# A change to a kernel

A Trainium2 kernel in Tile for eight cores. Each change is traced through the code before it is run; then its result is given, and at the end why.

## The inputs

From the reference program:

~~~python
kernel_name = 'mk_seq_postln_d1_jaxref_r8_65ff3b'
~~~

The reference program's inputs, by name, type and shape, before any split over the cores:

~~~text
L0_attn_hidden_states: bfloat16 [2, 1024, 128]
L0_attn_Wq: bfloat16 [128, 128]
L0_attn_bq: bfloat16 [128]
L0_attn_Wk: bfloat16 [128, 128]
L0_attn_bk: bfloat16 [128]
L0_attn_Wv: bfloat16 [128, 128]
L0_attn_bv: bfloat16 [128]
L0_ffn_ln1_g: bfloat16 [128]
L0_ffn_ln1_b: bfloat16 [128]
L0_ffn_ln2_g: bfloat16 [128]
L0_ffn_ln2_b: bfloat16 [128]
L0_ffn_wq: bfloat16 [128, 128]
L0_ffn_bq: bfloat16 [128]
L0_ffn_wk: bfloat16 [128, 128]
L0_ffn_bk: bfloat16 [128]
L0_ffn_wv: bfloat16 [128, 128]
L0_ffn_bv: bfloat16 [128]
L0_ffn_wo: bfloat16 [128, 128]
L0_ffn_bo: bfloat16 [128]
L0_ffn_gate_w: bfloat16 [128, 8]
L0_ffn_gate_b: bfloat16 [8]
L0_ffn_w1: bfloat16 [8, 128, 512]
L0_ffn_b1: bfloat16 [8, 512]
L0_ffn_w2: bfloat16 [8, 512, 128]
L0_ffn_b2: bfloat16 [8, 128]
~~~

## The kernel

This version passes the check below. Parts that the changes do not touch are left out, as marked.

~~~python
import contextlib
import math
import concourse.bass as bass
from concourse import mybir
BF = mybir.dt.bfloat16
F16 = mybir.dt.float16
F32 = mybir.dt.float32
I32 = mybir.dt.int32
U32 = mybir.dt.uint32
ACT = mybir.ActivationFunctionType
OP = mybir.AluOpType
AX = mybir.AxisListType
ENG = mybir.EngineType
EPS = 1e-5
SCALE = 1.0 / math.sqrt(8.0)
SHIFT2 = 50.0
FW = (130, 128)
ROWS, COVER = 2, 2
ACT_E = ((5, 6, 7), (1, 2, 4, 6, 7))
SUM_LO, SUM_HI = 1e-26, 1e30
GOOD = 8.0 * 128 * 64
def input_shard_spec():
    return {"L0_attn_hidden_states": ("core_a", None, None)}
def redo_with_row_max(tc, ins, out, w, j4, b4):
# ... lines 25 to 32 left out
    ):
        f32 = lambda shape, name: cp.tile(shape, F32, name="r_" + name)
        tmp = lambda shape, name: wp.tile(shape, F32, tag=name, name="r_" + name)
        mm = lambda: psM.tile([128, 512], F32, tag="m", name="r_m")
        every = f32([128, 8, 256], "every")
        mine = f32([128, 256], "mine")
        fin_all = cp.tile([128, 8, 256], BF, name="r_finall")
        fin = cp.tile([128, 256], BF, name="r_fin")
# ... lines 41 to 74 left out
        WT = cp.tile([128, 3, 128], BF, name="r_WT")
        XT = cp.tile([128, 1024], BF, name="r_XT")
        KT, V, Qm = f32([128, 1024], "KT"), f32([128, 8, 128], "V"), f32([128, 2, 16, 128], "Qm")
        pt = psT.tile([128, 2048], BF, tag="t", name="r_t")
# ... lines 79 to 83 left out
        pt = psT.tile([128, 2048], BF, tag="t", name="r_t")
# ... lines 85 to 87 left out
        def queries(t, wq, bias, src):
            p = mm()
            nc.tensor.matmul(p[:, 0:128], wq, src, start=True, stop=True)
            q = tmp([128, 128], "q")
            nc.vector.tensor_scalar(q[:], p[:, 0:128], bias, None, op0=OP.add)
            for h in range(16):
                nc.vector.tensor_scalar(Qm[:, t, h, :], q[:], hm[:, h : h + 1], None, op0=OP.mult)
        def attend(t, mask):
            o = tmp([128, 128], "o")
            for h in range(16):
                s = psS.tile([128, 1024], F32, tag="s", name="r_s")
# ... lines 99 to 117 left out
                ptr = psT.tile([128, 1024], F32, tag="t", name="r_tf")
# ... lines 119 to 132 left out
        def normalise(dst, y):
            st, mv, rs = tmp([128, 6], "st"), tmp([128, 2], "mv"), tmp([128, 1], "rs")
            nc.vector.bn_stats(st[:], y)
            nc.vector.bn_aggr(mv[:], st[:])
            nc.scalar.activation(rs[:], mv[:, 1:2], ACT.Ln, bias=eps[:])
            nc.scalar.activation(rs[:], rs[:], ACT.Exp, scale=-0.5)
            nc.vector.tensor_scalar(dst, y, mv[:, 0:1], rs[:], op0=OP.subtract, op1=OP.mult)
        def transposed(src):
            p = mm()
            nc.tensor.transpose(p[:, 0:128], src, idf[:])
            return p
        res = cp.tile([128, 2, 128], BF, name="r_res")
# ... lines 145 to 177 left out
        ) as cc:
# ... lines 179 to 205 left out
            for t in range(2):
# ... lines 207 to 223 left out
                ix = wp.tile([128, 8], U32, tag="ix", name="r_ix")
# ... lines 225 to 266 left out
def kernel(tc, ins, outs):
    out = outs[0]
    with tc.sbuf_pool(name="const", bufs=1) as cp:
        flag, kept = main_pass(tc, ins, out, cp)
        with tc.If(flag):
            redo_with_row_max(tc, ins, out, kept, kept["j4"], kept["b4"])
def main_pass(tc, ins, out, cp):
    nc = tc.nc
    A = lambda n: ins["L0_attn_" + n]
    Fn = lambda n: ins["L0_ffn_" + n]
    x2 = A("hidden_states")[0, :, :]
    AD = F16
# ... lines 279 to 284 left out
    ):
        spool = contextlib.ExitStack()
        psS = spool.enter_context(tc.psum_pool(name="psS", bufs=2))
        every = [cp.tile([128, 8, 128], AD, name=f"every{t}") for t in range(2)]
        fin_all = [cp.tile([128, 8, FW[t]], BF, name=f"fin{t}") for t in range(2)]
        mine = [cp.tile([128, 128], AD, name=f"mine{t}") for t in range(2)]
        fin = [cp.tile([128, FW[t]], BF, name=f"fmine{t}") for t in range(2)]
        xg = cp.tile([128, 8, 128], BF, name="xg")
        xsrc = x2.rearrange("(p c) f -> p c f", c=8)
        wqkv = cp.tile([128, 3, 128], BF, name="wqkv")
        colb = cp.tile([128, 9], BF, name="colb")
        col = lambda i, ap: nc.sync.dma_start(out=colb[:, i : i + 1], in_=ap[:].unsqueeze(1))
        ident = cp.tile([128, 128], BF, name="ident")
# ... lines 298 to 308 left out
        hm = cp.tile([128, 16], AD, name="hm")
# ... lines 310 to 319 left out
        warm = cp.tile([128, 512], BF, name="warm")
        nc.vector.memset(warm[:], 0.0)
        pid = nc.partition_id()
        pw = psS.tile([128, 1024], F32, tag="S", name="pw")
        def keep_pe(k, tile=pw, n=512):
            for _ in range(k):
                nc.tensor.matmul(tile[:, 0:n], warm[:, 0:128], warm[:, 0:n], start=True, stop=True)
# ... lines 327 to 329 left out
        xb = cp.tile([128, 2, 128], BF, name="xb")
        nc.sync.dma_start(out=xb[:, 0, :], in_=x2[bass.ds(j4 * 192 + 128, 128), :])
        bvb = cp.tile([128, 128], BF, name="bvb")
# ... lines 333 to 342 left out
        w2x = cp.tile([128, 4, 128], BF, name="w2x")
# ... lines 344 to 350 left out
        bob = cp.tile([128, 128], BF, name="bob")
# ... lines 352 to 354 left out
        gw = cp.tile([128, 8], BF, name="gw")
        nc.sync.dma_start(out=gw[:], in_=Fn("gate_w")[:, :])
        gb = cp.tile([128, 8], BF, name="gb")
        nc.sync.dma_start(out=gb[:], in_=Fn("gate_b")[:].unsqueeze(0).broadcast_to([128, 8]))
        b2s = cp.tile([8, 128], BF, name="b2s")
        nc.sync.dma_start(out=b2s[:], in_=Fn("b2")[:, :])
        vt = cp.tile([32, 128], BF, name="vt")
        nc.sync.dma_start(out=vt[:], in_=Fn("b1").rearrange("e (c f) -> (e c) f", f=128))
        w1s = cp.tile([128, 8, 512], BF, name="w1s")
        w2s = cp.tile([128, 32, 128], BF, name="w2s")
        def load_experts():
            nc.vector.tensor_copy(w1s[:, 0, 0:1], mine[1][:, 0:1])
            nc.sync.dma_start(out=w1s[:], in_=Fn("w1").rearrange("e h f -> h e f"))
        def load_experts2():
            nc.vector.tensor_copy(w2s[:, 0, 0:1], every[0][:, 0, 0:1])
            nc.sync.dma_start(out=w2s[:], in_=Fn("w2").rearrange("e (c f) h -> f (e c) h", f=128))
        V1 = cp.tile([128, 12, 16, 9], BF, name="V1")
        V2 = cp.tile([128, 8, 16, 9], BF, name="V2")
# ... lines 373 to 375 left out
        hm4 = cp.tile([128, 4], F32, name="hm4")
        bqm = cp.tile([128, 4], F32, name="bqm")
        HM4 = cp.tile([128, 4, 128], AD, name="HM4")
        nc.vector.tensor_reduce(out=hm4[:], in_=hm[:].rearrange("p (r a) -> p a r", a=4), op=OP.add, axis=AX.X)
        nc.vector.tensor_copy(HM4[:], hm4[:].unsqueeze(2).broadcast_to([128, 4, 128]))
        VEC = cp.tile([128, 9], F32, name="VEC")
        nc.gpsimd.tensor_copy(VEC[:, 0:1], colb[:, 0:1])
        nc.gpsimd.tensor_tensor(out=bqm[:], in0=hm4[:], in1=colb[:, 0:1].broadcast_to([128, 4]), op=OP.mult)
        HM = cp.tile([128, 16, 128], AD, name="HM")
# ... lines 385 to 387 left out
        ones = cp.tile([128, 1], BF, name="ones")
        nc.gpsimd.memset(ones[:], 1.0)
        nc.gpsimd.memset(fin[0][:, 128:130], 0.0)
        iota = cp.tile([128, 8], U32, name="iota")
        nc.gpsimd.iota(iota[:], pattern=[[1, 8]], base=0, channel_multiplier=0)
        ident16 = cp.tile([128, 128], AD, name="ident16")
        nc.gpsimd.tensor_copy(ident16[:], ident[:])
        identf = cp.tile([128, 128], F32, name="identf")
        nc.gpsimd.tensor_copy(identf[:], ident[:])
        mhalf = cp.tile([128, 1], F32, name="mhalf")
        nc.gpsimd.memset(mhalf[:], -0.5)
        epst = cp.tile([128, 1], F32, name="epst")
        nc.gpsimd.memset(epst[:], EPS)
        WT = cp.tile([128, 3, 128], BF, name="WT")
        XT = cp.tile([128, 1088], BF, name="XT")
        KT = cp.tile([128, 1088], AD, name="KT")
        KC = cp.tile([128, 128], AD, name="KC")
        XY = cp.tile([128, 128], BF, name="XY")
        Qs = cp.tile([128, 256], AD, name="Qs")
        KW = cp.tile([128, 320], AD, name="KW")
        Qm4 = cp.tile([128, 4, 128], AD, name="Qm4")
        Qm = cp.tile([128, 2, 16, 128], AD, name="Qm")
        blk = lambda T: T[:, 64:1088].rearrange("p (b k) -> p b k", k=64)
        XTv = XT[:, 64:1088].rearrange("k (p c) -> k c p", c=8)
        pts = [
            psO.tile([128, 1024], BF, tag="O", name="pt0"),
            psO.tile([128, 1024], BF, tag="O", name="pt1"),
            psS.tile([128, 2048], BF, tag="S", name="pt2"),
            psM.tile([128, 1024], BF, tag="m", name="pt3"),
        ]
        ptw = psM.tile([128, 1024], BF, tag="m", name="ptw")
        def xtr(c):
            off = c % 2 * 128
            nc.tensor.transpose(pts[c // 2][:, off : off + 128], xg[:, c, :], ident[:])
        def unpack(g):
            copy = (nc.vector.tensor_copy, nc.scalar.copy)[g % 2]
            copy(XTv[:, 2 * g : 2 * g + 2, :], pts[g][:, 0:256].rearrange("k (c p) -> k c p", p=128))
        def wtr(i, tile, off):
            nc.tensor.transpose(tile[:, off : off + 128], wqkv[:, i, :], ident[:])
# ... lines 427 to 440 left out
        def mask_heads(dst, q, h0, h1):
            nc.vector.tensor_tensor(
                out=dst[:, h0:h1, :], in0=q.unsqueeze(1).broadcast_to([128, h1 - h0, 128]), in1=HM[:, h0:h1, :],
                op=OP.mult,
            )
        pkc = psM.tile([128, 512], F32, tag="m", name="pkc")
# ... lines 447 to 449 left out
        pqa = psO.tile([128, 512], F32, tag="O", name="pqa")
        nc.tensor.matmul(pqa[:, 0:128], WT[:, 0, :], qwin(128), start=True, stop=True)
        pq = psM.tile([128, 512], F32, tag="m", name="pq")
        nc.tensor.matmul(pq[:, 0:192], WT[:, 0, :], qwin(192), start=True, stop=True)
        pkw = psO.tile([128, 512], F32, tag="O", name="pkw")
# ... lines 455 to 471 left out
        ptv = psM.tile([128, 1024], BF, tag="m", name="ptwv")
# ... lines 473 to 476 left out
        def kfull(i):
            pk = psM.tile([128, 512], F32, tag="m", name="pkf")
            parts = (((256, 512),), ((768, 256), (128, 128)))[i]
            off = 0
            evac = []
            for lo, n in parts:
                nc.tensor.matmul(pk[:, off : off + n], WT[:, 1, :], XT[:, lo : lo + n], start=True, stop=True)
                evac.append((KT[:, lo : lo + n], pk[:, off : off + n]))
                off += n
            return lambda: [nc.vector.tensor_copy(*e) for e in evac]
        r4 = lambda ap: ap.rearrange("p (c h d) -> p c h d", h=16, d=8)
        win = lambda T, blk0: T[:, bass.ds(j4 * 192 + 128 + 64 * blk0, 128)]
        def key_cols(T, c):
            if c < 8:
                return T[:, c * 128 : c * 128 + 128]
            if c == 9:
                return XY[:]
            return win(T, {8: 1, 10: 3}[c])
        def vproj(chunks, s0, pool, tag):
            n = len(chunks)
            pv = pool.tile([128, 512], F32, tag=tag, name="pv")
            for i, c in enumerate(chunks):
                nc.tensor.matmul(pv[:, i * 128 : i * 128 + 128], key_cols(XT, c), WT[:, 2, :], start=True, stop=True)
            return pv
        def vA():
            pv = vproj([0, 8, 9], 0, psM, "m")
            nc.vector.tensor_copy(V1[:, 0, :, 0:8], pv[:, 0:128].rearrange("p (h d) -> p h d", d=8))
            nc.vector.tensor_copy(V1[:, 8:10, :, 0:8], r4(pv[:, 128:384]))
        def qB():
            pq = psM.tile([128, 512], F32, tag="m", name="pqg")
            for i, (lo, hi, st) in enumerate(((0, 16, 15), (1, 15, 13))):
                nc.tensor.matmul(
                    pq[:, i * 32 : i * 32 + 32], WT[:, 0, :],
                    blk(XT).rearrange("k b (p c) -> k b p c", c=4)[:, lo:hi:st, :, bass.ds(j4, 1)], start=True, stop=True,
                )
            nc.vector.tensor_scalar(Qs[:, 192:256], pq[:, 0:64], bq1, None, op0=OP.add)
            mask_heads(Qm[:, 1], Qs[:, 128:256], 0, 8)
            mask_heads(Qm[:, 1], Qs[:, 128:256], 8, 16)
        def vB(chunks):
            pv = vproj(chunks, 0, psM, "m")
            if chunks[-1] == 10:
                nc.vector.tensor_copy(V1[:, 10, :, 0:8], pv[:, 384:512].rearrange("p (h d) -> p h d", d=8))
                nc.gpsimd.tensor_copy(V1[64:128, 11, :, 0:8], V1[64:128, 8, :, 0:8])
                chunks = chunks[:-1]
            n = len(chunks)
            nc.vector.tensor_copy(V1[:, chunks[0] : chunks[0] + n, :, 0:8], r4(pv[:, 0 : n * 128]))
        xbv = cp.tile([128, 2, 128], F32, name="xbv")
        def resid():
            nc.gpsimd.tensor_tensor(
                out=xbv[:], in0=xb[:], in1=bvb[:].unsqueeze(1).broadcast_to([128, 2, 128]), op=OP.add
            )
        bvc = cp.tile([128, 128], BF, name="bvc")
        def vecs():
            nc.gpsimd.tensor_copy(VEC[:, 1:9], colb[:, 1:9])
            nc.gpsimd.tensor_copy(bvc[:], VEC[:, 8:9].broadcast_to([128, 128]))
        chk = cp.tile([128, 4, 16], F32, name="chk")
        def safe_count():
            cl = wp.tile([128, 4, 16], F32, tag="cl", name="cl")
            nc.gpsimd.tensor_scalar(cl[:], chk[:], SUM_LO, SUM_HI, op0=OP.max, op1=OP.min)
            nc.vector.tensor_tensor(out=cl[:], in0=cl[:], in1=chk[:], op=OP.is_equal)
            with nc.allow_low_precision("a count up to 64"):
                nc.vector.tensor_reduce(out=fin[0][:, 128:129], in_=cl[:], op=OP.add, axis=AX.XY)
        def all_safe():
            pc = psM.tile([128, 512], F32, tag="m", name="pc")
            nc.tensor.matmul(pc[0:1, 0:8], ones[:], fin_all[0][:, :, 128], start=True, stop=True)
            tot = cp.tile([1, 1], F32, name="tot")
            nc.vector.tensor_reduce(out=tot[:], in_=pc[0:1, 0:8], op=OP.add, axis=AX.X)
            bad = cp.tile([1, 1], I32, name="bad")
            nc.vector.tensor_scalar(bad[:], tot[:], GOOD, None, op0=OP.not_equal)
            return nc.values_load(bad[:], min_val=0, max_val=1, skip_runtime_bounds_check_because="a comparison result")
# ... lines 547 to 550 left out
        ) as cc:
            class Job:
                def __init__(self, pair, KQ, O, V, shift, fix, tot, sset):
                    self.pair, self.KQ, self.O, self.V = pair, KQ, O, V
                    self.shift, self.fix, self.tot, self.sset = shift, fix, tot, sset
                def S(self):
                    self.s = psS.tile([128, 1024], F32, tag="S", name="S")
# ... lines 558 to 578 left out
                def E(self):
                    self.p = pp.tile([128, 1024], BF, tag="P", name="P")
                    w = self.width
                    nc.scalar.activation(self.p[:, 0:w], self.s[:, 0:w], ACT.Exp, bias=self.shift, scale=SCALE)
                def F(self):
                    return any([self.fix(self.p, off, nq, vc, hs) for (off, nq, vc, q0, hs) in self.pieces])
# ... lines 585 to 628 left out
            def fixB(P, off, nq, vc, hs):
                if vc == 7:
                    v = P[:, off : off + 256].rearrange("p (h q) -> p h q", h=4)
                    nc.gpsimd.memset(v[:, :, 32:48], 0.0)
                return vc == 7
            def rstd(var, name, scale=None, act=False):
                rs = wp.tile([128, 1], F32, tag="rs" + name, name="rs")
# ... lines 636 to 639 left out
                ve = wp.tile([128, 1], F32, tag="ve" + name, name="ve")
# ... lines 641 to 646 left out
            def stats(y):
                st = wp.tile([128, 6], F32, tag="st", name="st")
                nc.vector.bn_stats(st[:], y)
                mv = wp.tile([128, 2], F32, tag="mv", name="mv")
                nc.vector.bn_aggr(mv[:], st[:])
                return mv[:, 0:1], mv[:, 1:2]
            def normed(O, k, dst):
                rec = wp.tile([128, 16], F32, tag="rec", name="rec")
                nc.vector.reciprocal(rec[:], O[:, 0:16, 8])
                nc.vector.tensor_tensor(
                    out=dst.rearrange("p (h d) -> p h d", d=8), in0=O[:, 0:16, 0:8],
                    in1=rec[:].unsqueeze(2).broadcast_to([128, 16, 8]), op=OP.mult,
                )
                nc.vector.tensor_copy(chk[:, k, :], O[:, 0:16, 8])
            og = cp.tile([128, 16, 9], F32, name="og")
            nc.gpsimd.memset(og[:], 0.0)
            def take_diag():
                for a in range(4):
                    nc.vector.tensor_copy(
                        og[64:96, a:16:4, :], OT["1", 1][32 * a : 32 * a + 32, 16 + a : 32 : 4, :]
                    )
            x1 = cp.tile([128, 2, 128], F32, name="x1")
            Q2m = cp.tile([128, 2, 16, 128], AD, name="Q2m")
            K2T = cp.tile([128, 2, 512], AD, name="K2T")
            class Fin1:
                def __init__(self, t):
                    self.t = t
                def a(self, O, spare=None):
                    t = self.t
                    self.y = y = wp.tile([128, 128], F32, tag="y", name="y")
                    if t == 1:
                        osum = wp.tile([128, 16, 9], F32, tag="osum", name="osum")
                        nc.vector.tensor_tensor(out=osum[:], in0=O[:, 0:16, :], in1=og[:], op=OP.add)
                        O = osum
                    normed(O, t, y[:])
                    nc.vector.tensor_tensor(out=y[:], in0=y[:], in1=xbv[:, t, :], op=OP.add)
                    self.m, self.v = stats(y[:])
                    rs = rstd(self.v, "a", 1.0 + EPS)
                    if spare:
                        spare()
                    self.z = wp.tile([128, 128], AD, tag="z", name="z")
                    nc.vector.tensor_scalar(self.z[:], y[:], self.m, rs[:], op0=OP.subtract, op1=OP.mult)
                def b(self):
                    t = self.t
                    pz = psM.tile([128, 1024], AD, tag="m", name="pz")
                    nc.tensor.transpose(pz[:, 0:128], self.z[:], ident16[:])
                    nc.vector.tensor_scalar(mine[t][:], pz[:, 0:128], g1, b1l, op0=OP.mult, op1=OP.add)
                    inc = cc.remote_dma_broadcast_einops(
                        every[t][:], mine[t][:], remote_sem=cc.sems[t], repeat="R p f -> S p R f"
                    )
                    cc.wait_inc(cc.sems[t], inc, acquire=[every[t][:]])
                def c(self):
                    t = self.t
                    pq = psM.tile([128, 512], F32, tag="m", name="pq2")
                    nc.tensor.matmul(pq[:, 0:128], w2x[:, 0, :], mine[t][:], start=True, stop=True)
                    q2 = wp.tile([128, 128], AD, tag="q2", name="q2")
                    nc.vector.tensor_scalar(q2[:], pq[:, 0:128], bq2, None, op0=OP.add)
                    mask_heads(Q2m[:, t], q2[:], 0, 8)
                    mask_heads(Q2m[:, t], q2[:], 8, 16)
                def x1a(self):
                    self.rs1 = rstd(self.v, "b")
                def x1b(self):
                    nc.vector.tensor_scalar(
                        x1[:, self.t, :], self.y[:], self.m, self.rs1[:], op0=OP.subtract, op1=OP.mult
                    )
                def d(self):
                    t = self.t
                    pk = psM.tile([128, 512], F32, tag="m", name="pk3")
                    nc.tensor.matmul(pk[:], w2x[:, 1, :], every[t][:, bass.ds(b4, 4), :], start=True, stop=True)
                    nc.vector.tensor_copy(K2T[:, t, 0:128], pk[:, 0:128])
                    nc.vector.tensor_copy(K2T[:, t, 128:512], pk[:, 128:512])
                def e(self):
                    self.e1()
                    self.e2()
                def e1(self):
                    t = self.t
                    self.pv = pv = psM.tile([128, 512], F32, tag="m", name="pv3")
                    for s in range(4):
                        nc.tensor.matmul(
                            pv[:, s * 128 : s * 128 + 128], every[t][:, bass.ds(b4 + s, 1), :], w2x[:, 2, :],
                            start=True, stop=True,
                        )
                def e2(self):
                    t = self.t
                    nc.vector.tensor_copy(V2[:, 4 * t : 4 * t + 4, :, 0:8], r4(self.pv[:]))
            bo2 = cp.tile([128, 128], F32, name="bo2")
            B1C = cp.tile([128, 32], F32, name="B1C")
            NB1 = cp.tile([128, 32], F32, name="NB1")
            B1b = cp.tile([128, 32], BF, name="B1b")
            bw = cp.tile([128, 8], AD, name="bw")
            b2f = [cp.tile([128, 128], AD, name=f"b2f{t}") for t in range(2)]
            esel = cp.tile([128, 8, 128], AD, name="esel")
            ohT = cp.tile([128, 128], AD, name="ohT")
            dvsel = [cp.tile([8, 1], F32, name=f"dvsel{t}") for t in range(2)]
            def expert_consts():
                for t in range(2):
                    nc.gpsimd.memset(b2f[t][:], 0.0)
                nc.gpsimd.memset(ohT[:], 0.0)
                nc.gpsimd.tensor_copy(esel[:], ident16[:, 0:8].unsqueeze(2).broadcast_to([128, 8, 128]))
                for t in range(2):
                    nc.gpsimd.memset(dvsel[t][:], 1.0)
                    for e in ACT_E[t]:
                        nc.gpsimd.affine_select(
                            out=dvsel[t][:], in_=dvsel[t][:], compare_op=OP.not_equal, fill=0.0, base=-e,
                            pattern=[[0, 1]], channel_multiplier=1,
                        )
            def biases():
                pb = psM.tile([128, 512], F32, tag="m", name="pb")
                nc.tensor.matmul(pb[:, 0:128], bvc[:], w2x[:, 3, :], start=True, stop=True)
                nc.vector.tensor_tensor(out=bo2[:], in0=pb[:, 0:128], in1=bob[:], op=OP.add)
                pt = psM.tile([128, 1024], BF, tag="m", name="ptv")
                nc.tensor.transpose(pt[:, 0:32], vt[:], ident[0:32, 0:32])
                nc.vector.tensor_copy(B1C[:], pt[:, 0:32])
                nc.vector.tensor_scalar(NB1[:], B1C[:], -1.0, None, op0=OP.mult)
                nc.vector.tensor_copy(B1b[:], pt[:, 0:32])
            fold = {}
            def fold1(e):
                if e == 0:
                    fold["p"] = psM.tile([128, 512], F32, tag="m", name="pf")
                pf = fold["p"]
                for c in range(4):
                    i = e * 4 + c
                    nc.tensor.matmul(
                        pf[:, e : e + 1], w2s[:, i, :], B1b[:, i : i + 1], start=(c == 0), stop=(c == 3),
                    )
                if e == 7:
                    nc.vector.tensor_copy(bw[:], pf[:, 0:8])
            def fold2():
                pt = psM.tile([128, 1024], AD, tag="m", name="ptf")
                nc.tensor.transpose(pt[0:8, 0:128], bw[:], ident16[:])
                for t in range(2):
                    nc.vector.scalar_tensor_tensor(
                        out=b2f[t][0:8, :], in0=pt[0:8, 0:128], scalar=dvsel[t][:], in1=b2s[:], op0=OP.mult, op1=OP.add
                    )
            late = [None]
            class Tail:
                def __init__(self, t, exposed):
                    self.t, self.exposed = t, exposed
                    self.mids, self.pms, self.pys = {}, {}, {}
                def a(self, O):
                    t = self.t
                    self.on = wp.tile([128, 128], AD, tag="on", name="on")
                    normed(O, 2 + t, self.on[:])
                def pre(self):
                    self.x1b = wp.tile([128, 128], F32, tag="x1b", name="x1b")
                    nc.gpsimd.tensor_tensor(out=self.x1b[:], in0=x1[:, self.t, :], in1=bo2[:], op=OP.add)
                def b(self):
                    pz = psM.tile([128, 1024], AD, tag="m", name="pzo")
                    nc.tensor.transpose(pz[:, 0:128], self.on[:], ident16[:])
                    self.onT = wp.tile([128, 128], AD, tag="onT", name="onT")
                    nc.vector.tensor_copy(self.onT[:], pz[:, 0:128])
                def c(self):
                    po = psM.tile([128, 512], F32, tag="m", name="po")
                    nc.tensor.matmul(po[:, 0:128], self.onT[:], w2x[:, 3, :], start=True, stop=True)
                    self.x2t = wp.tile([128, 128], F32, tag="x2t", name="x2t")
                    nc.vector.tensor_tensor(out=self.x2t[:], in0=po[:, 0:128], in1=self.x1b[:], op=OP.add)
                    self.m, v = stats(self.x2t[:])
                    self.rs = rstd(v, "c", act=self.exposed)
                def c2(self):
                    m, rs = self.m, self.rs
                    self.z = wp.tile([128, 128], AD, tag="z2", name="z2")
                    nc.vector.tensor_scalar(self.z[:], self.x2t[:], m, rs[:], op0=OP.subtract, op1=OP.mult)
                    self.acc0 = wp.tile([128, 128], F32, tag="acc0", name="acc0")
                    if self.exposed:
                        self.acc1 = wp.tile([128, 128], F32, tag="acc1", name="acc1")
                        self.accs = [(self.x2t[:], self.acc0[:]), (x1[:, self.t, :], self.acc1[:])]
                        return
                    self.accs = [(self.acc0[:], self.acc0[:])]
                    nc.gpsimd.tensor_tensor(out=self.acc0[:], in0=self.x2t[:], in1=x1[:, self.t, :], op=OP.add)
                def merge(self):
                    nc.vector.tensor_tensor(out=self.acc0[:], in0=self.acc0[:], in1=self.acc1[:], op=OP.add)
                def d(self):
                    pz = psM.tile([128, 1024], AD, tag="m", name="pz2")
                    nc.tensor.transpose(pz[:, 0:128], self.z[:], ident16[:])
                    self.pz = pz
                    if not self.exposed:
                        self.d2()
                def d2(self):
                    self.h2 = wp.tile([128, 128], AD, tag="h2", name="h2")
                    nc.vector.tensor_scalar(self.h2[:], self.pz[:, 0:128], g2, b2l, op0=OP.mult, op1=OP.add)
                def gate(self):
                    pg = psM.tile([128, 512], F32, tag="m", name="pg")
                    nc.tensor.matmul(pg[:, 0:8], self.h2[:], gw[:], start=True, stop=True)
                    self.lgt = wp.tile([128, 8], F32, tag="lgt", name="lgt")
                    nc.vector.tensor_tensor(out=self.lgt[:], in0=pg[:, 0:8], in1=gb[:], op=OP.add)
                def ga(self):
                    self.mx = wp.tile([128, 8], F32, tag="mx", name="mx")
                    nc.vector.max(self.mx[:], self.lgt[:])
                def gb(self):
                    self.ix = wp.tile([128, 8], U32, tag="ix", name="ix")
                    nc.vector.max_index(self.ix[:], self.mx[:], self.lgt[:])
                def gc(self):
                    self.oh = wp.tile([128, 8], F32, tag="oh", name="oh")
                    nc.vector.tensor_tensor(
                        out=self.oh[:], in0=iota[:], in1=self.ix[:, 0:1].broadcast_to([128, 8]), op=OP.is_equal
                    )
                def ohb_(self):
                    self.ohb = wp.tile([128, 8], AD, tag="ohb", name="ohb")
                    nc.vector.tensor_copy(self.ohb[:], self.oh[:])
                def w1(self, e):
                    if late[0]:
                        pm = late[0].tile([128, 512], F32, tag="t", name="pmt")
                    else:
                        pm = psM.tile([128, 512], F32, tag="m", name="pm")
                    for f in range(4):
                        nc.tensor.matmul(
                            pm[:, f * 128 : f * 128 + 128], w1s[:, e, f * 128 : f * 128 + 128], self.h2[:],
                            start=True, stop=True,
                        )
                    self.pms[e] = pm
                def relu(self, e):
                    pm = self.pms[e]
                    mid = wp.tile([128, 512], AD, tag="mid", name="mid", bufs=4)
                    if e in ACT_E[self.t]:
                        for f in range(4):
                            sl = slice(f * 128, f * 128 + 128)
                            nc.scalar.activation(mid[:, sl], pm[:, sl], ACT.Relu, bias=B1C[:, e * 4 + f : e * 4 + f + 1])
                    else:
                        nc.vector.tensor_tensor(
                            out=mid[:].rearrange("p (c q) -> p c q", c=4),
                            in0=pm[:].rearrange("p (c q) -> p c q", c=4),
                            in1=NB1[:, e * 4 : e * 4 + 4].unsqueeze(2).broadcast_to([128, 4, 128]), op=OP.max,
                        )
                    self.mids[e] = mid
                def wr(self, e):
                    self.w1(e)
                    self.relu(e)
                def gate2(self):
                    pz = psM.tile([128, 1024], AD, tag="m", name="pz3")
                    nc.tensor.transpose(pz[0:8, 0:128], self.ohb[:], ident16[:])
                    nc.vector.tensor_copy(ohT[0:8, :], pz[0:8, 0:128])
                def gate3(self):
                    pbb = psM.tile([128, 512], F32, tag="m", name="pbb")
                    nc.tensor.matmul(pbb[:, 0:128], ohT[:], b2f[self.t][:], start=True, stop=True)
                    nc.vector.tensor_tensor(out=self.acc0[:], in0=pbb[:, 0:128], in1=self.acc0[:], op=OP.add)
                def w2(self, e):
                    mid = self.mids[e]
                    if late[0] and e % 2:
                        py = psM.tile([128, 512], F32, tag="m", name="py")
                    else:
                        py = psO.tile([128, 512], F32, tag="O", name="py")
                    if self.exposed:
                        nc.tensor.matmul(py[:, 0:128], esel[:, e, :], b2f[self.t][:], start=True, stop=False)
                    for f in range(4):
                        nc.tensor.matmul(
                            py[:, 0:128], mid[:, f * 128 : f * 128 + 128], w2s[:, e * 4 + f, :],
                            start=(not self.exposed and f == 0), stop=(f == 3),
                        )
                    self.pys[e] = py
                def acc(self, e, k=0):
                    src, dst = self.accs[k]
                    nc.vector.scalar_tensor_tensor(
                        out=dst, in0=self.pys[e][:, 0:128], scalar=self.oh[:, e : e + 1], in1=src,
                        op0=OP.mult, op1=OP.add,
                    )
                    self.accs[k] = dst, dst
                def wa(self, e):
                    self.w2(e)
                    self.acc(e)
                def fin1(self):
                    self.fin1a()
                    self.fin1b()
                def fin1a(self):
                    self.st = wp.tile([128, 6], F32, tag="st", name="st")
                    nc.vector.bn_stats(self.st[:], self.acc0[:])
                def fin1b(self):
                    mv = wp.tile([128, 2], F32, tag="mv", name="mv")
                    nc.vector.bn_aggr(mv[:], self.st[:])
                    self.m = mv[:, 0:1]
                    self.rs = rstd(mv[:, 1:2], "f", act=self.exposed)
                def fin2(self):
                    t = self.t
                    eng = nc.vector if self.exposed else nc.gpsimd
                    eng.tensor_scalar(
                        fin[t][:, 0:128], self.acc0[:], self.m, self.rs[:], op0=OP.subtract, op1=OP.mult
                    )
                    inc = cc.remote_dma_broadcast_einops(
                        fin_all[t][:], fin[t][:], remote_sem=cc.sems[2 + t], repeat="R p f -> S p R f"
                    )
                    cc.wait_inc(cc.sems[2 + t], inc, acquire=[fin_all[t][:]])
            OT = {}
            def O1(t):
                def get():
                    if ("1", t) not in OT:
                        OT["1", t] = psO.tile([128, 16 + 16 * t, 9], F32, tag="O", name=f"O1{t}")
                    return OT["1", t]
                return get
            def O2(t):
                def get():
                    if ("2", t) not in OT:
                        OT["2", t] = psO.tile([128, 16, 9], F32, tag="O", name=f"O2{t}")
                    return OT["2", t]
                return get
            def kq(K, Q):
                return lambda vc, hs, q0, nq: (K(vc, slice(0, 128)), Q[:, hs[0] : hs[0] + len(hs), q0 : q0 + nq])
            def kq_rows(K, Q):
                def get(vc, hs, q0, nq):
                    rows = slice(hs[0] * 8, hs[0] * 8 + 32)
                    return K(vc, rows), Q[rows, :, q0 : q0 + nq]
                return get
            def K1f(vc, rows):
                if vc == 0:
                    return KC[rows, :]
                if vc >= 8:
                    lo = {8: 64, 10: 192, 11: 64}[vc]
                    return KW[rows, lo : lo + 128]
                return KT[rows, vc * 128 : vc * 128 + 128]
            V1f = lambda vc, h: V1[:, vc, h, :]
            K2f = lambda vc, rows: K2T[rows, vc // 4, (vc % 4) * 128 : (vc % 4) * 128 + 128]
            V2f = lambda vc, h: V2[:, vc, h, :]
            jobs = []
            for t in range(2):
                ss = {}
                tot = 384 if t == 0 else 128 + 128 + 112
                jobs += [
                    Job(p, kq(K1f, Qm[:, t]), O1(t), V1f, 0.0, nofix if t == 0 else fixB, tot, ss) for p in s1_jobs(t)
                ]
            for j in jobs[0:ROWS]:
                j.KQ = kq_rows(K1f, Qm4)
            nA1 = 5
            n1 = len(jobs)
            s2 = []
            for t in range(2):
                ss = {}
                us = [[(vc, 0, 128, list(range(4 * r, 4 * r + 4)))] for vc in range(8) for r in range(4)]
                s2 += [
                    Job(us[i : i + 2], kq(K2f, Q2m[:, t]), O2(t), V2f, -SHIFT2, nofix, 1024, ss)
                    for i in range(0, 32, 2)
                ]
            jobs += s2[0:8] + s2[16 : 16 + COVER] + s2[8:16] + s2[16 + COVER :]
            n = len(jobs)
            nA2 = n1 + 16 + COVER
            f1 = [Fin1(t) for t in range(2)]
            tl = [Tail(0, False), Tail(1, True)]
            fill, pre = {}, {}
            before = lambda i, f: pre.setdefault(i, []).append(f)
            at = lambda i, f: fill.setdefault(i, []).append(f)
            at(0, qB)
            at(2, lambda: vB([1, 2, 3, 4]))
            at(3, lambda: vB([5, 6, 7, 10]))
            at(4, resid)
            at(n1 + 9, expert_consts)
            at(1, lambda: kfull(0)())
            at(nA1, vecs)
            at(nA1 + 5, take_diag)
            s = nA1 - 1
            at(s, lambda: f1[0].a(OT["1", 0], kfull(1)))
            at(s + 3, f1[0].b)
            at(s + 4, f1[0].c)
            at(s + 5, f1[0].x1a)
            at(s + 7, f1[0].x1b)
            before(s + 7, f1[0].d)
            at(s + 8, f1[0].e)
            at(s + 7, load_experts2)
            s = n1 - 1
            at(s, lambda: f1[1].a(OT["1", 1]))
            at(s + 3, f1[1].b)
            at(s + 4, f1[1].c)
            at(s + 6, biases)
            before(s + 7, f1[1].d)
            at(s + 9, f1[1].e)
            at(s + 3, load_experts)
            at(s + 5, f1[1].x1a)
            at(s + 8, f1[1].x1b)
            at(s + 10, tl[0].pre)
            at(s + 10, tl[1].pre)
            for e in range(8):
                at(s + 10 + e // 2, lambda e=e: fold1(e))
            at(s + 15, fold2)
            s = nA2 - 1
            t0 = tl[0]
            at(s, lambda: t0.a(OT["2", 0]))
            at(s + 1, t0.b)
            at(s + 2, t0.c)
            at(s + 2, t0.c2)
            before(s + 5, t0.d)
            for f in (t0.gate, t0.ga, t0.gb, t0.gc, t0.ohb_, lambda: t0.wr(0)):
                before(s + 6, f)
            at(s + 7, lambda: t0.wr(1))
            at(s + 8, t0.gate2)
            at(s + 8, lambda: t0.wa(0))
            at(s + 9, lambda: t0.wr(2))
            at(s + 10, lambda: t0.wa(1))
            at(s + 10, t0.gate3)
            at(s + 11, lambda: t0.wr(3))
            at(s + 12, lambda: t0.wa(2))
            at(s + 13, lambda: t0.wr(4))
            at(s + 13, lambda: t0.wa(3))
            jobs[0].S()
            jobs[0].E()
            jobs[1].S()
            jobs[1].E()
            pwo = psO.tile([128, 512], F32, tag="O", name="pwo")
            keep_pe(2, pwo)
            vA()
            keep_pe(1, pwo)
            pend = []
            for i in range(n):
                if i + 2 < n:
                    jobs[i + 2].S()
                    jobs[i + 2].E()
                for f in pre.get(i, []):
                    f()
                for j in pend:
                    j.PV()
                pend = []
                if jobs[i].F():
                    pend.append(jobs[i])
                else:
                    jobs[i].PV()
                for f in fill.get(i, []):
                    f()
            spool.close()
            mids = lambda b: out[b, 128:896, :].rearrange("(j p) f -> p j f", p=192)
            with tc.psum_pool(name="psT", bufs=4) as psT:
                t1 = tl[1]
                def keep_warm(k):
                    for _ in range(k):
                        pw = psT.tile([128, 512], F32, tag="t", name="pw")
                        nc.tensor.matmul(pw[:], warm[:, 0:128], warm[:], start=True, stop=True)
                late[0] = psT
                t1.a(OT["2", 1])
                t0.wr(5)
                t0.wr(6)
                t1.b()
                t0.w2(4)
                t1.c()
                t0.w1(7)
                t0.w2(5)
                t0.acc(4)
                t0.acc(5)
                t0.w2(6)
                keep_warm(3)
                t1.c2()
                t0.relu(7)
                t1.d()
                t0.acc(6)
                t1.d2()
                safe_count()
                t1.w1(0)
                t1.w1(1)
                t1.relu(0)
                t1.relu(1)
                t1.gate()
                t0.w2(7)
                t1.w1(2)
                t1.relu(2)
                t1.w1(3)
                t0.acc(7)
                t1.ga()
                t0.fin1a()
                t1.gb()
                t1.relu(3)
                t1.gc()
                t0.fin1b()
                t1.w2(0)
                t1.acc(0, 0)
                t1.wr(4)
                t1.w1(5)
                t1.w2(1)
                t1.acc(1, 1)
                t1.relu(5)
                t1.w2(3)
                t1.acc(3, 0)
                t1.wr(6)
                t0.fin2()
                t1.w2(2)
                t1.acc(2, 1)
                t1.wr(7)
                t1.w2(5)
                t1.acc(5, 0)
                t1.w2(4)
                t1.acc(4, 1)
                t1.merge()
                t1.w2(6)
                t1.acc(6)
                t1.w2(7)
                t1.acc(7)
                for b in range(2):
                    nc.sync.dma_start(out=mids(b)[0:128], in_=fin_all[0][:, 4 * b : 4 * b + 4, 0:128])
                t1.fin1()
                t1.fin2()
                flag = all_safe()
            for b in range(2):
                eng = (nc.sync, nc.gpsimd)[b]
                eng.dma_start(out=mids(b)[128:192], in_=fin_all[1][0:64, 4 * b : 4 * b + 4, :])
            for g, base in enumerate((0, 960, 64, 896)):
                eng = (nc.scalar, nc.gpsimd, nc.sync, nc.gpsimd)[g]
                eng.dma_start(
                    out=out[:, base : base + 64, :].rearrange("b (p j) f -> p b (j f)", j=4),
                    in_=fin_all[1][64 + 16 * g : 80 + 16 * g, :, :].rearrange("p (b j) f -> p b (j f)", b=2),
                )
        kept = dict(
            ident=ident, hm=hm, colb=colb, xg=xg, w2x=w2x, gw=gw, w1s=w1s, w2s=w2s, wqkv=wqkv, bvb=bvb, bob=bob,
            vt=vt, b2s=b2s, gb=gb, iota=iota, j4=j4, b4=b4,
        )
    return flag, kept
~~~

## The check

Each version is built for the chip and then run in the instruction-level simulator with its race detector on. The run must end, and the outputs must be finite and agree with the reference within bounds. A version can fail by a data race, a semaphore race, a deadlock, NaN or inf, wrong values, a read of memory that it has not written, or a refusal by the build. The simulator fills memory that was never written with NaN and refuses most reads of bytes that still belong to an earlier tile. Tile gives a tile its slot at its first write; tiles of one tag take their slots in the order in which the code first writes them, while other ready work may be reordered; a deadlock over slots is found when the kernel is built.

## Change 1, to the kernel above

~~~diff
--- before.py
+++ after.py
@@ -1000,7 +1000,7 @@
             at(s + 7, load_experts2)
             s = n1 - 1
             at(s, lambda: f1[1].a(OT["1", 1]))
-            at(s + 3, f1[1].b)
+            before(s + 4, f1[1].b)
             at(s + 4, f1[1].c)
             at(s + 6, biases)
             before(s + 7, f1[1].d)
~~~

### Trace

1. The diff has one hunk. `at(s + 3, f1[1].b)` becomes `before(s + 4, f1[1].b)`, with `s = n1 - 1`. The call moves from `fill[n1+2]` to `pre[n1+3]`. Its body is unchanged: `pz` in pool `psM` tag `m`, a TensorE transpose, a VectorE write of `mine[1]`, the broadcast into `every[1]`, and the wait on `cc.sems[1]`.

2. The loop order decides where the call lands. Trip `i` runs `jobs[i + 2].S()`, `jobs[i + 2].E()`, then `pre.get(i, [])`, then pending `PV`, then `F`/`PV` of job `i`, then `fill.get(i, [])`. In the old order trip n1+2 ended with the fills and `b` was among them. In the new order `b` runs in trip n1+3 after `jobs[n1+5].S()` and `.E()`, before `PV` of job n1+3. `s1_jobs` is left out, so n1 has no printed number. `s2` has 32 jobs, so n = n1 + 32 and both trips are reached.

3. Does the source tile `self.z` still precede the call? `f1[1].a` is in `fill[n1-1]` and writes `self.z`; its tag `z` is next allocated by no later `Fin1`, since there are only two. The transpose input is therefore written. This closes.

4. Is `c` still behind `b`? `at(s + 4, f1[1].c)` is in `fill[n1+3]`, and `pre[n1+3]` runs earlier in the same trip. `c` reads `mine[1]` after `b` wrote it. That is closed by the loop order.

5. Is `d` still behind `b`? `before(s + 7, f1[1].d)` is in `pre[n1+6]` and reads `every[1]`, three trips later, behind `cc.wait_inc(cc.sems[1], inc, acquire=[every[t][:]])`. The increment and the wait travel together with `b`, and `cc.sems[1]` keeps its single use. `f1[1].e` at n1+8 is later still. Nothing is disturbed in the remote exchange.

6. PSUM slots: does moving `pz` in tag `m` strand a slot? `pz` is consumed by the very next VectorE instruction in `b`, and the `S` and `P` tiles issued between belong to other pools. The release of `pz` depends only on that transpose and that read. No cycle appears.

7. Other readers of `mine[1]`: the deferred expert load uses it as a gate.
`nc.vector.tensor_copy(w1s[:, 0, 0:1], mine[1][:, 0:1])`
This is in `load_experts`, registered by `at(s + 3, load_experts)`, so it lies in `fill[n1+2]`. Formerly the list for n1+2 held `f1[1].b` first, because its `at` came earlier in the setup, and `load_experts` after it. The copy then read column 0 of a `mine[1]` that `b` had just written.

8. Who writes `mine[1]` before the copy now? The trips are: n1-1 runs `a`, writing `z`; n1+2 runs `load_experts`, reading `mine[1][:, 0:1]` on 128 partitions; n1+3 runs `b`, whose `nc.vector.tensor_scalar(mine[t][:], pz[:, 0:128], ...)` with t = 1 is the write. Among the printed lines that is the only write into `mine[1]`. `f1[0].b` writes `mine[0]`, a separate tile with its own name. Stretches of `main_pass` are left out, but none is shown to touch `mine[1]`.

9. Could Tile's ordering rescue it? Dependencies follow the order in which the code traces accesses. A read traced before the write gives a write-after-read edge: the write in `b` waits for the copy, rather than the copy for the write. Reordering of ready work cannot reverse that edge. Moreover, the slot of `mine[1]` is given at its first write, which is now after its first read.

10. Does it matter that the copied value is discarded? The following `dma_start` overwrites all of `w1s`, so the outputs would not carry the stray column. The fault is the read itself: it touches bytes that were never written under this name, NaN-filled or belonging to no live tile.

11. Weighing: the copy precedes the sole printed write on every schedule, so this is certain and is met before any numeric result. A NaN report on the copied element is a secondary form of the same event. Semaphores, slots and the later consumers all hold. The forecast is a read of unwritten memory, at `load_experts` on `mine[1]`.

Verdict before the run: it reads memory that it has not written, or goes out of bounds (chance of passing: 4 in 100).

### Result

The version read memory that it had not written, or went out of bounds.

~~~text
concourse.bass_interp.WorkerFailure: Worker process crashed during simulation: 1 (exit code 1), 2 (exit code 1), 3 (exit code 1), 4 (exit code 1), 5 (exit code 1), 6 (exit code 1), 7 (exit code 1), 8 (exit code 1)
Worker 1 raised RuntimeError: Attempt to read data for sbuf tensor mine1_119 (id: 11) accessed memory that's uninitialized
(The other workers' errors are in this exception's `raised`, and on stderr.)
~~~

## Trying a fix

Steps 7 to 9 found this fault. The message's `mine1_119` is `mine[1]`, read as an uninitialized SBUF tensor on workers 1 to 8 by the gate copy of `load_experts`, still in `fill[n1+2]`. A repair must put that copy after the moved `b`; registering it in `fill[n1+3]` keeps the change.

~~~diff
--- before.py
+++ after.py
@@ -1006,5 +1006,5 @@
             before(s + 7, f1[1].d)
             at(s + 9, f1[1].e)
-            at(s + 3, load_experts)
+            at(s + 4, load_experts)
             at(s + 5, f1[1].x1a)
             at(s + 8, f1[1].x1b)
~~~

With `s = n1 - 1`, `b` runs in `pre[n1+3]` and the gate copy in `fill[n1+3]`, so `mine[1]` is written before it is read. The copy and the DMA only move one trip later. `w1s` is first used by `t0.wr(0)`, far behind, and its tile is allocated once. The remaining risk is slot order: `pz` in tag `m` is now taken after a later `S`, but nothing else in that tag lies between. Chance of passing: 93 in 100.

The patched version passed the check.

The run confirms that the copy moved to `fill[n1+3]` meets written bytes; it was not run on a chip. The patch cures the fault, keeps the moved `b`, and gives up only the load's earlier place. "on workers 1 to 8": the uninitialized read is printed for Worker 1 alone, the others only as crashed. "must put that copy after": a gate column from an already written tile would also avoid this read.

## Why change 1 failed

Most reads of a tile need an earlier traced write of the same bytes; Tile does not by itself make a read wait for a write traced after it. The check's statement lists a read of memory that was never written among the failures. Before the change, the order of the `at` calls protected the copy: `b` stood ahead of `load_experts` in one fill list.

On a chip the stray column would be overwritten by the `dma_start` into all of `w1s` before any expert matmul, so by the code the output would not change.

The trace in hindsight. The forecast was right, by the real cause. Steps 7 and 8 decided it, and step 9 rightly added that the edge could only run from the read to the write.

Of step 10's two alternatives, "NaN-filled or belonging to no live tile", the second is not what the message reports: it names the tensor of `mine[1]` and calls its bytes `uninitialized`. The step's point that the `dma_start` overwrites all of `w1s` stands.

Step 8 rested partly on left-out stretches of `main_pass`; the message confirms that nothing there had filled the column before the copy ran. The pass of the patched version bears out steps 4 to 6, which found the later consumers, the exchange and the slots undisturbed.

To carry over. When a callback that writes a tile is moved to a later place in a hand-built schedule, list every callback that reads the tile, including one-column copies that only hold back a DMA, and compare their trip, their list and their position in that list with the new place of the write.
